# Deeper pipelining of the w2 preparation in the last attention group (buffers moved and doubled, loads and stores reordered) and an earlier schedule for the next chunk's attention outputs in the MLP loop

A Trainium2 kernel in raw Bass, reviewed for correctness before it was run.

## The reference

~~~python
import numpy as np
import jax
import jax.numpy as jnp
def _softmax(x, axis=-1):
    return jax.nn.softmax(x, axis=axis)
def _gelu(x):
    return jax.nn.gelu(x, approximate=True)
def _silu(x):
    return jax.nn.silu(x)
def _sigmoid(x):
    return jax.nn.sigmoid(x)
def _layernorm(x, axis=-1, eps=1e-05):
    m = jnp.mean(x, axis=axis, keepdims=True)
    v = jnp.var(x, axis=axis, keepdims=True)
    return (x - m) / jnp.sqrt(v + eps)
def _scatter_add(tgt, idx, src, axis=0):
    return tgt.at[idx].add(src)
def _segment_sum(src, seg, n):
    return jax.ops.segment_sum(src, seg, n)
kernel_name = 'mk_cond_seq_d1_seqx_r2_a3c5b6'
def setup_inputs(seed: int=0):
    np.random.seed(seed)
    _w = jnp.asarray
    def _rec_inputs():
        import jax
        import jax.numpy as jnp
        _rk = jax.random.key(seed)
        x = -0.0003482 + 1 * jax.random.normal(jax.random.fold_in(_rk, 1), (2, 2048, 576), jnp.float32)
        _lenS = 2048 - jax.random.randint(jax.random.fold_in(_rk, 7), (2,), 0, max(1, 2048 // 4) + 1, jnp.int32)
        _lenS2 = 2048 - jax.random.randint(jax.random.fold_in(_rk, 8), (2,), 0, max(1, 2048 // 4) + 1, jnp.int32)
        cond_1152 = 0.00257642 + 1.0011 * jax.random.normal(jax.random.fold_in(_rk, 11), (2, 576), jnp.float32)
        return (x, cond_1152)
    x, cond_1152 = _rec_inputs()
    def _L0_cond_setup():
        import jax, jax.numpy as jnp
        import numpy as np
        H = 576
        NH = 16
        HD = H // NH
        MLP = int(H * 4.0)
        EPS = 1e-06
        def _ln(z, scale=None):
            m = jnp.mean(z, axis=-1, keepdims=True)
            v = jnp.mean(jnp.square(z - m), axis=-1, keepdims=True)
            y = (z - m) * jax.lax.rsqrt(v + EPS)
            if scale is not None:
                y = y * scale
            return y
        key = jax.random.key(seed)
        ks = jax.random.split(key, 16)
        B, N = (16, 512)
        x = jax.random.normal(ks[0], (B, N, H), dtype=jnp.float32)
        c = jax.random.normal(ks[1], (B, H), dtype=jnp.float32)
        def xav(k, fan_in, fan_out):
            lim = np.sqrt(6.0 / (fan_in + fan_out))
            return jax.random.uniform(k, (fan_in, fan_out), jnp.float32, -lim, lim)
        w_mod = 0.02 * jax.random.normal(ks[2], (H, 6 * H), dtype=jnp.float32)
        b_mod = 0.02 * jax.random.normal(ks[3], (6 * H,), dtype=jnp.float32)
        w_qkv = xav(ks[4], H, 3 * H)
        b_qkv = jnp.zeros((3 * H,), jnp.float32)
        g_q = jnp.ones((HD,), jnp.float32)
        g_k = jnp.ones((HD,), jnp.float32)
        w_proj = xav(ks[5], H, H)
        b_proj = jnp.zeros((H,), jnp.float32)
        w1 = xav(ks[6], H, MLP)
        b1 = jnp.zeros((MLP,), jnp.float32)
        w2 = xav(ks[7], MLP, H)
        b2 = jnp.zeros((H,), jnp.float32)
        return dict(x=x, c=c, w_mod=w_mod, b_mod=b_mod, w_qkv=w_qkv, b_qkv=b_qkv, g_q=g_q, g_k=g_k, w_proj=w_proj, b_proj=b_proj, w1=w1, b1=b1, w2=w2, b2=b2)
    _L0_cond_all = _L0_cond_setup()
    _L0_cond_in = {k: v for k, v in _L0_cond_all.items() if k in ('w_mod', 'b_mod', 'w_qkv', 'b_qkv', 'g_q', 'g_k', 'w_proj', 'b_proj', 'w1', 'b1', 'w2', 'b2')}
    del _L0_cond_all
    return {'x': x, 'cond_1152': cond_1152, 'L0_cond_w_mod': _L0_cond_in['w_mod'], 'L0_cond_b_mod': _L0_cond_in['b_mod'], 'L0_cond_w_qkv': _L0_cond_in['w_qkv'], 'L0_cond_b_qkv': _L0_cond_in['b_qkv'], 'L0_cond_g_q': _L0_cond_in['g_q'], 'L0_cond_g_k': _L0_cond_in['g_k'], 'L0_cond_w_proj': _L0_cond_in['w_proj'], 'L0_cond_b_proj': _L0_cond_in['b_proj'], 'L0_cond_w1': _L0_cond_in['w1'], 'L0_cond_b1': _L0_cond_in['b1'], 'L0_cond_w2': _L0_cond_in['w2'], 'L0_cond_b2': _L0_cond_in['b2']}
def reference(x, cond_1152, L0_cond_w_mod, L0_cond_b_mod, L0_cond_w_qkv, L0_cond_b_qkv, L0_cond_g_q, L0_cond_g_k, L0_cond_w_proj, L0_cond_b_proj, L0_cond_w1, L0_cond_b1, L0_cond_w2, L0_cond_b2):
    import jax
    import jax.numpy as jnp
    def _L0_cond_ref(x, c, w_mod, b_mod, w_qkv, b_qkv, g_q, g_k, w_proj, b_proj, w1, b1, w2, b2):
        import jax, jax.numpy as jnp
        import numpy as np
        H = 576
        NH = 16
        HD = H // NH
        MLP = int(H * 4.0)
        EPS = 1e-06
        def _ln(z, scale=None):
            m = jnp.mean(z, axis=-1, keepdims=True)
            v = jnp.mean(jnp.square(z - m), axis=-1, keepdims=True)
            y = (z - m) * jax.lax.rsqrt(v + EPS)
            if scale is not None:
                y = y * scale
            return y
        B, N, _ = x.shape
        mod = jax.nn.swish(c) @ w_mod + b_mod
        sh_msa, sc_msa, g_msa, sh_mlp, sc_mlp, g_mlp = jnp.split(mod, 6, axis=1)
        xn = _ln(x) * (1 + sc_msa[:, None, :]) + sh_msa[:, None, :]
        qkv = xn @ w_qkv + b_qkv
        qkv = qkv.reshape(B, N, 3, NH, HD).transpose(2, 0, 3, 1, 4)
        q, k, v = (qkv[0], qkv[1], qkv[2])
        q = _ln(q, g_q)
        k = _ln(k, g_k)
        attn = jax.nn.softmax(jnp.einsum('bhqd,bhkd->bhqk', q, k) * HD ** (-0.5), axis=-1)
        o = jnp.einsum('bhqk,bhkd->bhqd', attn, v)
        o = o.transpose(0, 2, 1, 3).reshape(B, N, H) @ w_proj + b_proj
        x = x + g_msa[:, None, :] * o
        xn2 = _ln(x) * (1 + sc_mlp[:, None, :]) + sh_mlp[:, None, :]
        h = jax.nn.gelu(xn2 @ w1 + b1, approximate=True)
        x = x + g_mlp[:, None, :] * (h @ w2 + b2)
        return x
    x = _L0_cond_ref(x, cond_1152, L0_cond_w_mod, L0_cond_b_mod, L0_cond_w_qkv, L0_cond_b_qkv, L0_cond_g_q, L0_cond_g_k, L0_cond_w_proj, L0_cond_b_proj, L0_cond_w1, L0_cond_b1, L0_cond_w2, L0_cond_b2)
    return x
_drawn_inputs = setup_inputs
def setup_inputs(seed=0):
    import zlib
    import numpy as np
    out = dict(_drawn_inputs(seed))
    spreads = {'L0_cond_b_qkv': (0.0, 0.33),
     'L0_cond_g_q': (1.0, 0.6),
     'L0_cond_g_k': (1.0, 0.6),
     'L0_cond_b_proj': (0.0, 0.289),
     'L0_cond_b1': (0.0, 0.361),
     'L0_cond_b2': (0.0, 0.329)}
    factors = {'L0_cond_b_mod': 4.309}
    for name, (base, spread) in spreads.items():
        noise = np.random.default_rng([zlib.crc32(name.encode()), seed]).standard_normal(out[name].shape)
        drawn = base * np.exp(spread * noise) if base else spread * noise
        out[name] = jnp.asarray(drawn.astype(out[name].dtype))
    for name, factor in factors.items():
        out[name] = (out[name] * factor).astype(out[name].dtype)
    return out
~~~

## The kernel before

This version passed the check below.

Parts that the change does not touch are left out, as marked.

~~~python
import concourse.bass as bass
import numpy as np
from concourse import mybir
from collections import namedtuple
from contextlib import ExitStack
F32 = mybir.dt.float32
F16 = mybir.dt.float16
F32R = mybir.dt.float32r
BF16 = mybir.dt.bfloat16
I32 = mybir.dt.int32
ALU = mybir.AluOpType
ACT = mybir.ActivationFunctionType
AX = mybir.AxisListType
B, N, H = 2, 2048, 576
NH = 16
HD = H // NH
MLP = 4 * H
EPS = 1e-6
P = 128
KF = H // P
KT = H - KF * P
KC = KF + 1
CH = 512
TPC = CH // P
NCH = N // CH
NT = N // P
GH = 4
NG = NH // GH
GW = GH * HD
QK = 2 * GH
RW = HD + 1
HP = P // 2
SW = 3 * HD + 1
SP = 112
FT = MLP // P
PAIRS = FT // 2
RING, W1_BLOCKS = 4, 5
BLOCKS = W1_BLOCKS + 7
A_OF = (0, 1, 6, 5, 4, 2, 3)
B_OF = (3, 5, 0, 1, 6, 2, 4)
HALF = H // 2
BLOCK = FT * HALF
WS = 64.0
STEPS = NT // 2
UNITS = GH * NCH
LAG = 3
NP = 4
SPLIT = (4, 5, 6, 7)
SPLITS = len(SPLIT)
NZ, NL = 2, 4
VW = HP + RW
LOW_AT = LAG + 1
SAFE = 64.0
OT = 2
OS = 4 * 16
# ... lines 56 to 60 left out
class Start:
    AHEAD = 2
    SLICED = KC + 1
    COLS = 3 * GW
    def __init__(self, nc, ctx, keep, place, ps, wq, xhi, x, c, w_mod, b_mod, w_qkv, b_qkv, g_q, g_k, b2, gates_dram):
        sb = lambda n, s, d, at: place("st_" + n, s, d, at)
        sem = lambda n: ctx.enter_context(nc.semaphore("st_" + n))
# ... lines 68 to 235 left out
    def cut_high_tail(self, act, g):
# ... lines 237 to 243 left out
        act.activation(self.bias_hi[96:97], st[96:97, KC, :], ACT.Copy, scale=WS).then_inc(self.high, 1)
    def lower(self, out, src, hi):
        return self.nc.vector.scalar_tensor_tensor(out=out, in0=src, scalar=WS, in1=hi, op0=ALU.mult, op1=ALU.subtract)
    def cut_low(self, dve, g):
# ... lines 248 to 303 left out
def attention_mlp(nc, keep, place, x, c, w_mod, b_mod, w_qkv, b_qkv, g_q, g_k, b2, sums_dram, den_dram, rden_dram, mods_dram, out, halves,
                  w_proj, b_proj, w1, b1, w2, gates_dram):
    with ExitStack() as ctx:
        sem = lambda n: ctx.enter_context(nc.semaphore("at_" + n))
        xf = x.rearrange("b n h -> (b n) h")
        GROUPS = B * NG
        TILES = (GROUPS - 1) * NT
        STATS_IN, RSTD_IN, HATS_IN = NG - 4, NG - 3, NG - 2
        LATE_FROM = 9
        HOLE = 11 * P
        SINGLES_FROM = 4
        single_msq = sem('single_msq')
        EPS_BY_POOL = range(UNITS // 2 + 2, UNITS + 2)
        HAT_GROUPS, HAT_FIRST, HAT_TRIPLES, HAT_SPLIT = (HATS_IN, HATS_IN + 1), (0, 6, 10), (5, 3), 3
        PARTS = ((0, 0, 4, 2, 0), (1, 0, 4, 4, 1), (2, 0, 2, 5, 2), (2, 2, 4, 6, 3), (3, 0, 1, 7, 4), (3, 1, 2, 8, 4), (3, 2, 3, 9, 5), (3, 3, 4, 10, 5))
        RAWS, STORED = 10, (4, 4, 2, 2, 2, 2)
# ... lines 320 to 352 left out
        ps = ctx.enter_context(nc.psum_tensor("at_ps", [P, 8, 512], F32))
# ... lines 354 to 376 left out
        SLICED = NG
        SLICES = Mlp.SLICES
# ... lines 379 to 388 left out
        SPLIT_UNITS = (GROUPS - 1) * UNITS
# ... lines 390 to 412 left out
        def _(sp):
# ... lines 414 to 447 left out
            def store_sums(G, u):
                U = G * UNITS + u
# ... lines 450 to 467 left out
            def unit(G, u):
                U = G * UNITS + u
# ... lines 470 to 472 left out
                if G in HAT_GROUPS and u == 0:
                    sp.wait_ge(scores_ready, G * UNITS * STEPS)
                    both = start.later[G % 2][:, 2:6, HOLE // 2:HOLE // 2 + HALF]
                    sp.dma_start(both, bcast(mods_dram.rearrange("v (a n) -> (v a) n", a=2), 0, P)).then_inc(n_rows, 16)
                    load_hat(hat_in(G, 1)[1])
                if G == HATS_IN and u == LATE_FROM:
                    sp.wait_ge(scores_ready, (G * UNITS + UNITS // 2) * STEPS)
                    for i, row in enumerate((scale_row[1], shift_row[1])):
                        sp.dma_start(row, bcast(mods_dram.rearrange("v (a n) -> (v a) n", a=2)[2 * i:2 * i + 2], 0, P)).then_inc(n_rows, 16)
# ... lines 482 to 491 left out
                if G == 1 and u == 0:
                    sp.wait_ge(scores_ready, UNITS * STEPS)
                    sp.wait_ge(start.w_loaded, 16 * 8)
                    start.load_words(sp, 1)
                if G < GROUPS - 1:
                    sp.wait_ge(t_low, U + 2)
                    sp.wait_ge(t_high, 2 * U + 3)
                    if G in HAT_GROUPS and u == HOLE // P:
                        sp.wait_ge(n_turned, 32 * (HAT_FIRST[1] if G == HATS_IN else NT) + 32)
                    sp.dma_start_transpose(qkT[(G + 1) % 2][:, :, bass.ds(u * P, P)],
                                           tstk[:, :, :].rearrange("p e n -> p (e n)")).then_inc(t_stored, 16)
                if U == 0:
                    start.load_words(sp, 0)
                if U:
                    store_sums((U - 1) // UNITS, (U - 1) % UNITS)
                if G == STATS_IN and u >= UNITS // 2:
                    load_row(2 * u - UNITS + 1)
                if G == GROUPS - 2 and u == rest.DEN_IN:
                    rest.load_den(sp, 0)
                if G == GROUPS - 2 and u == UNITS - 1:
                    rest.store_rden(sp, 0)
                if G == GROUPS - 1:
                    if u == 0:
                        sp.wait_ge(w_stored, 32 * SLICES + 32)
                    rest.sync_early(sp, u)
                    rest.sync_blocks(sp, u)
                if r is not None:
                    sp.wait_ge(n_lo, r + 2)
                    if r + 1 not in (HAT_FIRST[2], NT):
                        load_hat(r + 1)
                    for part, whole in ((hat_hi, xhi), (hat_lo, xlo)):
                        sp.dma_start_transpose(whole[:, :, r * P:(r + 1) * P], part[hat_in(G, u)[2]]).then_inc(n_turned, 16)
            for G in range(GROUPS):
                for u in range(UNITS):
                    unit(G, u)
            store_sums(GROUPS - 1, UNITS - 1)
            sp.wait_ge(oT_stored, OS * (GROUPS * UNITS + OT))
            rest.sync(sp)
        @block.gpsimd
        def _(pool):
            def head(Hh):
# ... lines 533 to 536 left out
                else:
                    pool.wait_ge(exp_done, (Hh * NCH - 1) * STEPS + 3)
                if Hh >= 2:
                    pool.wait_ge(low_p_used, (Hh - 1) * NCH * SPLITS)
                rows = v32[:, part * NT + 2 * SPLIT[0]:part * NT + 2 * SPLIT[-1] + 2, h, :]
                pool.tensor_copy(vr[:, a, :, 0:RW], rows).then_inc(v_high, 1)
# ... lines 543 to 622 left out
        def _(act):
# ... lines 624 to 634 left out
            def keep_sums(U):
                act.wait_ge(low_p_used, splits_before(U))
                act.wait_ge(pv_done, U * STEPS + 1)
                act.wait_ge(oT_stored, (U + 1) * OS)
                act.copy(oT[:, :], acc[0:VW, ((U + 1) % 2) * CH:((U + 1) % 2 + 1) * CH]).then_inc(oT_ready, 1)
# ... lines 640 to 653 left out
            def unit(G, u):
                U = G * UNITS + u
                at_end = isinstance(u, int) and u == UNITS - 1
                first = isinstance(u, int) and U == 0
                X = U + 1
                tail, fresh = G < GROUPS - 1, G < GROUPS - 2 or (G == GROUPS - 2 and not at_end)
                row = (G % 2) * NT if at_end else ((G + 1) % 2) * NT + u + 1
                for s in range(STEPS):
                    n = U * STEPS + s
                    act.wait_ge(scores_ready, n + 1)
                    V, t = divmod(n - NP, STEPS)
                    if is_split(V, t):
# ... lines 666 to 796 left out
        def _(dve):
# ... lines 798 to 819 left out
            def round_p(U, s):
                n = split_number(U, s)
                dve.wait_ge(exp_done, U * STEPS + s + 3)
                if n >= NZ:
                    V, k = divmod(n - NZ, SPLITS)
                    dve.wait_ge(pv_done, V * STEPS + SPLIT[k] + 2)
                    dve.wait_ge(low_p_ready, n - NZ + 1)
                nc.vector.tensor_copy(pr[:, n % NZ, :], p[:, s % NP, :]).then_inc(rounded, 1)
            def low_p(U, s):
                n = split_number(U, s)
                dve.wait_ge(rounded, n + 1)
                if n >= NL:
                    dve.wait_ge(low_p_used, n - NL + 1)
                nc.vector.tensor_tensor(rest_of_p[:, n % NL, :], p[:, s % NP, :], pr[:, n % NZ, :].bitcast(F32), ALU.subtract).then_inc(low_p_ready, 1)
            def stats_row(G, u, s):
# ... lines 835 to 854 left out
            def unit(G, u):
                U = G * UNITS + u
                at_end = isinstance(u, int) and u == UNITS - 1
                first = isinstance(u, int) and U == 0
                X = U + 1
# ... lines 860 to 1054 left out
        def _(pe):
            def scores(G, U, h, qc, s):
                pe.wait_ge(exp_done, U * STEPS + s + 1)
                qk = qkT[G % 2]
                keys = P if on_whole(U, s) else HP
                for a in range(2):
                    for c in range(0, P, keys):
                        key = (2 * s + a) * P + c
                        last = nc.tensor.matmul(ps[c:c + keys, 2 * (s % 2) + a, :], qk[0:SW, GH + h, key:key + keys],
                                                qk[0:SW, h, qc * CH:(qc + 1) * CH], start=True, stop=True)
                last.then_inc(scores_ready, 1)
            def on_whole(U, s):
                V, t = divmod(U * STEPS + s - LAG, STEPS)
# ... lines 1068 to 1070 left out
            def sums(U, s):
                G, h = U // UNITS, U % UNITS // NCH
                pe.wait_ge(exp_done, U * STEPS + s + 3)
                for a in range(2):
                    last = nc.tensor.matmul(acc[a * HP:a * HP + RW, bank_of(U)], v32[:, (G % 2) * NT + 2 * s + a, h, :], p[:, s % NP, a * CH:(a + 1) * CH],
# ... lines 1076 to 1086 left out
            def sums_low(U, s):
                Hh, k, n = U // NCH, SPLIT.index(s), split_number(U, s)
                pe.wait_ge(low_p_ready, n + 1)
                for a in range(2):
                    last = nc.tensor.matmul(acc[a * HP:a * HP + RW, bank_of(U)], v16[:, Hh % 2, 2 * k + a, :], rest_of_p[:, n % NL, a * CH:(a + 1) * CH],
                                            start=False, stop=(s == STEPS - 1), skip_group_check=True)
                last.then_inc(low_p_used, 1)
            def tile_products(X, t, G, some):
                ops = list(split_products(xhi, xlo, wq, slice(t * P, (t + 1) * P), slice(None)))
# ... lines 1096 to 1209 left out
            for G in range(GROUPS):
                with pe.If(pe_unsafe > 0):
                    with pe.Fori(0, GH * NT) as n:
# ... lines 1213 to 1217 left out
                        else:
                            pe.wait_ge(t_stored, 16 * G * NT + 16)
                            pe.wait_ge(t_yn, G * UNITS + 1)
                        pe.wait_ge(exp_done, G * UNITS * STEPS + 2)
                        pe.wait_ge(g_max, g + 1)
                        for c in range(NCH):
# ... lines 1224 to 1244 left out
def w1_places(w1, k, f, n):
# ... lines 1246 to 1249 left out
    return tuple(of(side * KT, (side + 1) * KT, 2 * KF) for side in (odd, 1 - odd))
Halves = namedtuple("Halves", "wp w1 w2")
Ends = namedtuple("Ends", "t_mm t_yn t_stored scores_ready pv_done exp_done oT_ready oT_stored low_p_used all_splits")
class Mlp:
    UNITS_DONE = B * NG * UNITS
    TILES = (B * NG - 1) * NT
    CHUNKS = B * NCH
    DW = NH * N // P
    SLICES = KC + 1 + KC * 4
    DEN_IN, INVERT_IN = 12, 14
    MULTIPLY_IN, LOW_IN = ({u: k for k, u in enumerate(at)} for at in ((1, 3, 4, 5, 7), (2, 4, 5, 6, 8)))
    SUMS_AT = {2: 2, 4: 3, 5: 4}
    HIGH_IN = MULTIPLY_IN
    PROJECT_IN = {9 + i: i for i in range(TPC)}
    PROJECT_AT = (None, (0, 14), None, None, None, None, None, None)
    NORMAL_IN = {10 + i: i for i in range(TPC)}
    TURN_IN = 14
    TURN_AT, AFFINE_AT, LOW_X_AT = ({s: k for k, s in enumerate(at)} for at in ((0, 1, 3, 4, 6), (1, 2, 4, 5, 7), (2, 3, 5, 6)))
    ADD_AT, LOW_AT = ({j: k for k, j in enumerate(at)} for at in ((0, 2, 4, 5, 7), (1, 3, 5, 6, 8)))
    TURN_WITH = {2: (0, 1), 3: (2, 3), 4: (4,)}
    def __init__(self, nc, ctx, keep, place, ps, ends, x, sums_dram, den_dram, rden_dram, out, halves, b1, w2, gates_dram):
        sb = lambda n, s, d, at: place("ml_" + n, s, d, at)
        sem = lambda n: ctx.enter_context(nc.semaphore("ml_" + n))
        self.nc, self.keep, self.ps, self.ends = nc, keep, ps, ends
        self.xf = x.rearrange("b n h -> (b n) h")
        self.outf = out.rearrange("b n h -> (b n) h")
        self.sums_dram, self.den_dram, self.rden_dram, self.gates_dram = sums_dram, den_dram, rden_dram, gates_dram
        self.halves, self.b1, self.w2 = halves, b1, w2
        self.wp = sb("wp", [P, 10, H], F16, 0)
        self.ring = sb("ring", [P, RING, BLOCK], F16, 11520)
        self.ohi = sb("ohi", [P, KC, CH], F16, 52992)
        self.olo = sb("olo", [P, KC, CH], F16, 58112)
        held = sb("held", [P, 2 * 3 * CH], F32, 63232)
        self.tok = held[:, 0:TPC * KC * P].rearrange("p (i n) -> p i n", i=TPC)
        self.slot = held[:, :].rearrange("p (s v n) -> p s v n", s=2, v=3)
        self.xhi = sb("xhi", [P, KC, CH], F16, 75520)
        self.xlo = sb("xlo", [P, KC, CH], F16, 80640)
        self.aff = sb("aff", [P, 2, CH], F32, 85760)
        self.gates = sb("gates", [P, B, 3, H], F32, 89856)
        self.part = sb("part", [P, 2, H], F32, 103680)
        self.x1 = sb("x1", [P, 2 * TPC, H], F32, 108288)
        self.hid = sb("hid", [P, 7, PAIRS, 2, CH // 2], F16, 126720)
        self.g32 = sb("g32", [P, 2, 2 * CH], F32, 191232)
        self.mix = sb("mix", [P, 5, CH // 2], F32, 199424)
        self.corner = sb("corner", [P, 2, HALF], F32, 204544)
        self.den = [sb(f"den{b}", [P, 2 * self.DW], F32, 207104) for b in range(B)]
        self.w2_in = sb("w2_in", [P, 2, 4, HALF], F32, 176384)
        self.w2_mix = sb("w2_mix", [P, 5, HALF], F32, 185600)
        self.w2_hi = sb("w2_hi", [P, 7, HALF], F16, 191360)
        self.w2_lo = sb("w2_lo", [P, 7, HALF], F16, 195392)
        self.stats = sb("stats", [P, TPC, 2, 6], F32, 209152)
        self.mv = sb("mv", [P, TPC, 2], F32, 209344)
        self.rstd = sb("rstd", [P, 2, TPC], F32, 209376)
        self.b1col = sb("b1col", [P, FT], F32, 209408)
        self.held_loaded, self.x_loaded, self.stored = [sem("held_loaded0"), sem("held_loaded1")], sem("x_loaded"), sem("stored")
        self.den_loaded, self.rden_ready, self.rden_stored = sem("den_loaded"), sem("rden"), sem("rden_stored")
        self.added, self.den_added = sem("added"), sem("den_added")
        self.o_ready, self.ohi_ready, self.olo_ready = sem("o"), sem("ohi"), sem("olo")
        self.pair_ready, self.pair_taken, self.x1_ready = sem("pair"), sem("pair_taken"), sem("x1r")
        self.stats_ready, self.mv_ready, self.var_ready, self.rstd_ready, self.y_ready, self.x1b_ready = (
            sem("stats"), sem("mv"), sem("var"), sem("rstd"), sem("y"), sem("x1b"))
        self.xt_ready, self.aff_ready, self.xhi_ready, self.xlo_ready = (
# ... lines 1312 to 1315 left out
        self.ring_loaded = [sem(f"ring_loaded{n}") for n in range(RING)]
        self.w2_in_loaded, self.w2_step, self.w2_stored = (sem("w2_" + n) for n in ("in_loaded", "step", "stored"))
        self.gates_loaded, self.b1_loaded = sem("gates_loaded"), sem("b1_loaded")
        self.blank, self.wp_loaded = sem("blank"), sem("wp_loaded")
# ... lines 1320 to 1343 left out
    def credits(self):
        for n, (s_, credit) in enumerate(((self.stored, 16), (self.gelu_done, 2), (self.xlo_ready, 1))):
            self.nc.vector.memset(self.keep.gate[:, 24 + n:25 + n], 0.0).then_inc(s_, credit)
    def load_sums(self, sp, J, ks):
        for k in ks:
            rows = P if k < KF else KT
# ... lines 1350 to 1363 left out
    def load_wp(self, sp):
        wp, rows = self.wp, lambda half, r0, r1: self.halves.wp[half, r0:r1, :]
        for half in range(2):
            sp.dma_start(wp[:, half * KF:(half + 1) * KF, :], rows(half, 0, KF * P).rearrange("(k p) n -> p k n", p=P)).then_inc(self.wp_loaded, 16)
            sp.dma_start(wp[half * KT:(half + 1) * KT, 8, :], rows(half, KF * P, H)).then_inc(self.wp_loaded, 16)
        sp.wait_ge(self.blank, 1)
        sp.dma_start(wp[0:KT, 9, :], rows(0, KF * P, H)).then_inc(self.wp_loaded, 16)
        for half, row in ((0, 64), (1, 96)):
            sp.dma_start(wp[row:row + 1, 9, :], rows(half, H, H + 1)).then_inc(self.wp_loaded, 16)
    def load_block(self, sp, J, b):
        n = J * BLOCKS + b
# ... lines 1375 to 1379 left out
        if b < W1_BLOCKS:
            width = min(FT - 4 * b, 4) * (2 * KF + 1) * P
            src = self.halves.w1.rearrange("p f a s n -> p (f a s n)")[:, b * 4 * (2 * KF + 1) * P:b * 4 * (2 * KF + 1) * P + width]
        else:
            width, src = BLOCK, self.halves.w2[B_OF[b - W1_BLOCKS]].rearrange("p j h n -> p (j h n)")
        sp.dma_start(self.ring[:, slot, 0:width], src).then_inc(self.ring_loaded[slot], 16)
    def block_used(self, sp, J, b):
        if b < W1_BLOCKS:
            sp.wait_ge(self.up_ready, J * FT + min(4 * b + 4, FT))
        else:
            sp.wait_ge(self.m_done, J * 7 + b - W1_BLOCKS + 1)
    def block(self, pe, J, b):
        n = J * BLOCKS + b
        pe.wait_ge(self.ring_loaded[n % RING], 16 * (n // RING + 1))
        return self.ring[:, n % RING, :]
    def sync_blocks(self, sp, u):
        if 1 <= u <= PAIRS:
            sp.wait_ge(self.w2_step, 4 * u)
            for half, part in enumerate((self.w2_hi, self.w2_lo)):
                sp.dma_start(self.halves.w2[:, :, u - 1, half, :].rearrange("m p n -> p m n"), part[:, :, :]).then_inc(self.w2_stored, 16)
        if u < PAIRS:
            if u == 0:
                sp.wait_ge(self.ends.low_p_used, self.ends.all_splits)
            if u >= 2:
                sp.wait_ge(self.w2_step, 4 * u - 4)
            for k in range(2):
                f = u + k * PAIRS
                sp.dma_start(self.w2_in[:, u % 2, 2 * k:2 * k + 2, :].rearrange("p a n -> p (a n)"), self.w2[f * P:(f + 1) * P, :]).then_inc(self.w2_in_loaded, 16)
    def vector_blocks(self, dve, u, s):
        if not 1 <= u <= PAIRS:
            return
        nc, j = self.nc, u - 1
        w, mix, hi, lo = self.w2_in[:, j % 2, :, :], self.w2_mix, self.w2_hi, self.w2_lo
        if s == 0:
            dve.wait_ge(self.w2_in_loaded, 32 * j + 32)
            if j == 0:
                dve.wait_ge(self.ends.low_p_used, self.ends.all_splits)
            nc.vector.tensor_tensor(mix[:, 0:2, :], w[:, 0:2, :], w[:, 2:4, :], ALU.subtract)
            nc.vector.tensor_tensor(mix[:, 2:4, :], bcast(w[:, 0, :], 1, 2), w[:, 1:4:2, :], ALU.add)
            nc.vector.tensor_tensor(mix[:, 4, :], w[:, 2, :], w[:, 3, :], ALU.add).then_inc(self.w2_step, 1)
        if s == 2:
            if j:
                dve.wait_ge(self.w2_stored, 32 * j)
            dve.wait_ge(self.w2_step, 4 * j + 1)
            nc.vector.tensor_scalar(hi[:, 0:5, :], mix[:, :, :], WS, None, ALU.mult)
            nc.vector.tensor_scalar(hi[:, 5:7, :], w[:, 0:4:3, :], WS, None, ALU.mult).then_inc(self.w2_step, 1)
        if s == 4:
            dve.wait_ge(self.w2_step, 4 * j + 2)
            nc.vector.scalar_tensor_tensor(out=lo[:, 0:5, :], in0=mix[:, :, :], scalar=WS, in1=hi[:, 0:5, :], op0=ALU.mult, op1=ALU.subtract).then_inc(self.w2_step, 1)
            nc.vector.scalar_tensor_tensor(out=lo[:, 5:7, :], in0=w[:, 0:4:3, :], scalar=WS, in1=hi[:, 5:7, :], op0=ALU.mult, op1=ALU.subtract).then_inc(self.w2_step, 1)
    def load_den(self, sp, b):
        for part in range(2):
            sp.dma_start(self.den[b][:, part * self.DW:(part + 1) * self.DW], self.den_half(self.den_dram[part], b)).then_inc(self.den_loaded, 16)
    def store_rden(self, sp, b):
        sp.wait_ge(self.rden_ready, b + 1)
        sp.dma_start(self.den_half(self.rden_dram, b), self.den[b][:, self.DW:2 * self.DW]).then_inc(self.rden_stored, 16)
    def sync_early(self, sp, u):
        ends = self.ends
        if u == 0:
            sp.wait_ge(ends.t_mm, self.TILES)
            sp.wait_ge(ends.t_stored, 16 * self.TILES + 16)
            sp.wait_ge(ends.scores_ready, (self.UNITS_DONE - UNITS) * STEPS)
            sp.wait_ge(self.rden_stored, 16)
            self.load_sums(sp, 0, (0, 1))
            self.load_wp(sp)
        if u == 1:
            sp.wait_ge(ends.pv_done, (self.UNITS_DONE - UNITS) * STEPS + 1)
            self.load_x(sp, 0)
            sp.dma_start(self.gates[:, :, :, :].rearrange("p b v n -> p (b v n)"), bcast(self.gates_dram, 0, P)).then_inc(self.gates_loaded, 16)
            with self.nc.allow_non_contiguous_dma(reason="a short vector"):
                for odd in range(2):
                    sp.dma_start(self.b1col.rearrange("p (f a) -> p f a", a=2)[:, :, odd],
                                 self.b1[odd * PAIRS * P:(odd + 1) * PAIRS * P].rearrange("(f p) -> p f", p=P)).then_inc(self.b1_loaded, 16)
        if u in self.SUMS_AT:
            self.load_sums(sp, 0, (self.SUMS_AT[u],))
# ... lines 1455 to 1457 left out
        if u == UNITS - 1:
            sp.wait_ge(self.xt_ready, KC)
            self.load_sums(sp, 1, (0, 1))
    def sync(self, sp):
        quarter = lambda J, a, h: (self.outf[J * CH + a * CH // 2:J * CH + (a + 1) * CH // 2, h * HALF:(h + 1) * HALF].rearrange("(i p) n -> p i n", p=P),
                                   self.x1[:, (J % 2) * TPC + 2 * a:(J % 2) * TPC + 2 * a + 2, h * HALF:(h + 1) * HALF])
        def store(J):
            sp.wait_ge(self.out_ready, 4 * (J + 1))
            sp.dma_start(self.outf[J * CH:(J + 1) * CH, :].rearrange("(i p) n -> p i n", p=P),
                         self.x1[:, (J % 2) * TPC:(J % 2 + 1) * TPC, :]).then_inc(self.stored, 16)
        sp.wait_ge(self.ends.pv_done, self.UNITS_DONE * STEPS + 1)
        sp.wait_ge(self.w2_stored, 32 * PAIRS)
        self.load_den(sp, 1)
        for J in range(self.CHUNKS):
            more = J + 1 < self.CHUNKS
            if J:
                store(J - 1)
            if more:
                self.load_x(sp, J + 1)
                self.load_sums(sp, J + 1, (2,))
            self.load_block(sp, J, 4)
            if more:
                self.load_sums(sp, J + 1, (3,))
            self.load_block(sp, J, 5)
            if more:
                self.load_sums(sp, J + 1, (4,))
            if J == 0:
                self.store_rden(sp, 1)
                sp.wait_ge(self.rden_stored, 16 * B)
            for b in range(6, BLOCKS):
                self.load_block(sp, J, b)
            if more:
                self.load_block(sp, J + 1, 0)
                if J + 2 < self.CHUNKS:
                    sp.wait_ge(self.xt_ready, (J + 2) * KC)
                    self.load_sums(sp, J + 2, (0, 1))
                for b in range(1, RING):
                    self.load_block(sp, J + 1, b)
        last = self.CHUNKS - 1
        for n, (a, h) in enumerate(((1, 0), (0, 1), (1, 1), (0, 0))):
            sp.wait_ge(self.out_ready, 4 * last + n + 1)
            sp.dma_start(*quarter(last, a, h)).then_inc(self.stored, 16)
# ... lines 1500 to 1510 left out
    def gpsimd(self, pool):
        pool.wait_ge(self.gates_loaded, 16)
        for J in range(self.CHUNKS):
# ... lines 1514 to 1518 left out
            if J == 0:
                pool.wait_ge(self.ends.pv_done, self.UNITS_DONE * STEPS + 1)
            pool.wait_ge(self.y_ready, J + 1)
            for i in range(TPC):
                row = self.x1[:, (J % 2) * TPC + i, :]
                last = pool.tensor_tensor(row, row, self.gates[:, J // NCH, 2, :], ALU.add)
            last.then_inc(self.x1b_ready, 1)
    def high_o(self, act, J, k):
        act.wait_ge(self.o_ready, J * KC + k + 1)
        act.copy(self.ohi[:, k, :], self.total(k)).then_inc(self.ohi_ready, 1)
# ... lines 1529 to 1545 left out
    def scalar(self, act):
# ... lines 1547 to 1553 left out
        def high(J, j):
            n = J * PAIRS + j
            act.wait_ge(self.gelu_done, 2 * n + 2 + 2)
            act.copy(self.hid[:, 5:7, j, 0, :], self.quarters(n)[:, 0:4:3, :]).then_inc(self.hhi_ready, 1)
            act.wait_ge(self.mixed, 3 * n + 1)
            act.copy(self.hid[:, 0:2, j, 0, :], self.mix[:, 0:2, :]).then_inc(self.hhi_ready, 1)
            act.wait_ge(self.mixed, 3 * n + 3)
            act.copy(self.hid[:, 2:5, j, 0, :], self.mix[:, 2:5, :]).then_inc(self.hhi_ready, 1)
        def take(J, idx, out, rows, quarters):
            if rows:
                act.wait_ge(self.x1_ready, rows)
            if quarters:
                act.wait_ge(self.out_ready, quarters)
            act.wait_ge(self.m_done, 7 * J + idx + 1)
            act.copy(out, self.m_banks(idx)).then_inc(self.m_copied, 1)
        act.wait_ge(self.b1_loaded, 32)
        act.wait_ge(self.w2_stored, 32 * PAIRS)
        for J in range(self.CHUNKS):
            more = J + 1 < self.CHUNKS
            for j in range(PAIRS):
                gelu(J, 2 * j)
                gelu(J, 2 * j + 1)
                high(J, j)
                if more and j in self.ADD_AT:
                    self.high_o(act, J + 1, self.ADD_AT[j])
            take(J, 0, self.part[:, 1, :].rearrange("p (i n) -> p i n", i=2), TPC * (J + 2) if more else TPC * (J + 1), 4 * J)
            take(J, 1, self.corner[:, :, :], 0, 4 * J)
            if more:
                for k in self.TURN_WITH[2]:
                    self.affine(act, J + 1, k)
            take(J, 3, self.corner[:, :, :], 0, 4 * J + 1)
            if more:
                for k in self.TURN_WITH[3] + self.TURN_WITH[4]:
                    self.affine(act, J + 1, k)
    def add_o(self, dve, J, k):
        dve.wait_ge(self.held_loaded[k % 2], 16 * (self.per_chunk[k % 2] * J + self.so_far[k]))
        self.nc.vector.tensor_tensor(self.total(k), self.total(k), self.slot[:, k % 2, 1, :], ALU.add).then_inc(self.added, 1)
    def multiply_o(self, dve, J, k):
        dve.wait_ge(self.added, J * KC + k + 1)
        self.nc.vector.tensor_tensor(self.total(k), self.total(k), self.slot[:, k % 2, 2, :], ALU.mult).then_inc(self.o_ready, 1)
    def low_o(self, dve, J, k):
        rows = P if k < KF else KT
        dve.wait_ge(self.ohi_ready, J * KC + k + 1)
# ... lines 1597 to 1602 left out
    def vector_early(self, dve, u, s):
        if u == 0 and s == 2:
            dve.wait_ge(self.ends.t_mm, self.TILES)
            self.nc.vector.memset(self.wp[64:P, 9, :], 0.0).then_inc(self.blank, 1)
            self.nc.vector.memset(self.olo[64:P, KF, :], 1.0)
# ... lines 1608 to 1654 left out
    def vector(self, dve):
# ... lines 1656 to 1681 left out
        def hidden(J, j):
# ... lines 1683 to 1685 left out
            if n:
                dve.wait_ge(self.hlo_ready, 3 * n)
            nc.vector.tensor_tensor(mix[:, 0:2, :], q[:, 0:2, :], bcast(q[:, 3, :], 1, 2), ALU.add).then_inc(self.mixed, 1)
            nc.vector.tensor_tensor(mix[:, 2:4, :], q[:, 1:3, :], q[:, 0:4:3, :], ALU.subtract).then_inc(self.mixed, 1)
            nc.vector.tensor_tensor(mix[:, 4, :], q[:, 0, :], q[:, 2, :], ALU.add).then_inc(self.mixed, 1)
            dve.wait_ge(self.hhi_ready, 3 * n + 1)
            nc.vector.tensor_tensor(hid[:, 5:7, j, 1, :], q[:, 0:4:3, :], hid[:, 5:7, j, 0, :], ALU.subtract).then_inc(self.hlo_ready, 1)
            dve.wait_ge(self.hhi_ready, 3 * n + 2)
            nc.vector.tensor_tensor(hid[:, 0:2, j, 1, :], mix[:, 0:2, :], hid[:, 0:2, j, 0, :], ALU.subtract).then_inc(self.hlo_ready, 1)
            dve.wait_ge(self.hhi_ready, 3 * n + 3)
            nc.vector.tensor_tensor(hid[:, 2:5, j, 1, :], mix[:, 2:5, :], hid[:, 2:5, j, 0, :], ALU.subtract).then_inc(self.hlo_ready, 1)
        def down(J, turn):
            u, v = (self.part[:, n, :].rearrange("p (i n) -> p i n", i=2) for n in range(2))
# ... lines 1699 to 1730 left out
            finish(c, 8, 0, 1)
            low_x(4)
            dve.wait_ge(self.m_done, done + 6)
            fold(u, u, M(5), ALU.add)
            finish(u, 10, 1, 1)
            dve.wait_ge(self.m_done, done + 7)
            fold(v, v, M(6), ALU.add)
            finish(v, 12, 0, 0)
        dve.wait_ge(self.ends.oT_stored, OS * (self.UNITS_DONE + OT))
        dve.wait_ge(self.w2_stored, 32 * PAIRS)
        for J in range(self.CHUNKS):
            more = J + 1 < self.CHUNKS
            for j in range(PAIRS):
                hidden(J, j)
                if J == 0 and j == PAIRS // 2:
                    self.invert_den(dve, 1)
                if more and j in self.ADD_AT:
                    self.add_o(dve, J + 1, self.ADD_AT[j])
                    self.multiply_o(dve, J + 1, self.ADD_AT[j])
                if more and j in self.LOW_AT:
                    self.low_o(dve, J + 1, self.LOW_AT[j])
            if more:
                project(J + 1, TPC + TPC * J)
            down(J, more)
    def turn_y(self, pe, J, ks):
        pe.wait_ge(self.y_ready, J + 1)
        for k in ks:
            if k >= 2 or J:
                pe.wait_ge(self.aff_ready, J * KC + k - 1 if k >= 2 else J * KC)
            for i in range(TPC):
                last = self.nc.tensor.transpose(self.tr_bank(k)[:, i * P:(i + 1) * P], self.tok[:, i, k * P:(k + 1) * P], self.keep.ident[:, :])
            last.then_inc(self.xt_ready, 1)
    def tensor_early(self, pe, u, s):
        if u in self.PROJECT_IN and self.PROJECT_AT[s]:
            i, (n0, n1) = self.PROJECT_IN[u], self.PROJECT_AT[s]
            ops = list(split_products(self.ohi, self.olo, self.wp, slice(i * P, (i + 1) * P), slice(0, H)))
            if n0 == 0:
                if i == 0:
                    pe.wait_ge(self.olo_ready, KC)
                    pe.wait_ge(self.wp_loaded, 16 * 7)
                    pe.wait_ge(self.ends.t_yn, self.TILES + 1)
                else:
                    pe.wait_ge(self.pair_taken, i)
# ... lines 1774 to 1784 left out
    def tensor(self, pe):
# ... lines 1786 to 1795 left out
        def project(J, r0):
# ... lines 1797 to 1799 left out
            for i in range(TPC):
                if J == 1 and i == 1:
                    pe.wait_ge(ends.oT_ready, self.UNITS_DONE + OT)
                by_token(i, r0 + i, split_products(self.ohi, self.olo, self.wp, slice(i * P, (i + 1) * P), slice(0, H)))
        def up(J):
# ... lines 1805 to 1819 left out
            if J == 0:
                pe.wait_ge(ends.exp_done, self.UNITS_DONE * STEPS + 2)
            for f in range(0, FT - 2, 4):
                m = J * FT + f
# ... lines 1824 to 1836 left out
        def down(J, turn):
            for idx in range(7):
# ... lines 1839 to 1849 left out
                for j in range(PAIRS):
                    if idx == 0:
                        pe.wait_ge(self.hlo_ready, 3 * (J * PAIRS + j + 1))
                    h = self.hid[:, A_OF[idx], j, :, :]
                    for i in range(2):
# ... lines 1855 to 1867 left out
class Keep:
    def __init__(self, ctx, nc):
        sb = lambda n, s, d: ctx.enter_context(nc.sbuf_tensor(n, s, d))
# ... lines 1871 to 1880 left out
def dit_block(nc, x, c, w_mod, b_mod, w_qkv, b_qkv, g_q, g_k, w_proj, b_proj, w1, b1, w2, b2, out, o_dram, gates_dram):
    sums_dram = nc.dram_tensor("head_sums", (2, B * NCH, H, CH), F32, kind="Internal").ap()
    den_dram = nc.dram_tensor("head_den", (2, B * NCH, NH, CH), F32, kind="Internal").ap()
    rden_dram = nc.dram_tensor("head_rden", (B * NCH, NH, CH), F32, kind="Internal").ap()
    mods_dram = nc.dram_tensor("mod_rows", (2, H), F32, kind="Internal").ap()
    halves = Halves(nc.dram_tensor("w_proj_halves", (2, H + 1, H), F16, kind="Internal").ap(),
                    nc.dram_tensor("w1_halves", (P, FT // 2, 2, 2 * KF + 1, P), F16, kind="Internal").ap(),
                    nc.dram_tensor("w2_halves", (7, P, FT // 2, 2, HALF), F16, kind="Internal").ap())
    with ExitStack() as ctx:
        keep = Keep(ctx, nc)
        def place(name, shape, dtype, at):
            with ExitStack() as one:
                if at:
                    one.enter_context(nc.sbuf_tensor(name + "_below", [P, at // 4], F32))
                return one.enter_context(nc.sbuf_tensor(name, shape, dtype))
        attention_mlp(nc, keep, place, x, c, w_mod, b_mod, w_qkv, b_qkv, g_q, g_k, b2, sums_dram, den_dram, rden_dram, mods_dram, out, halves,
                      w_proj, b_proj, w1, b1, w2, gates_dram)
_INS = ["x", "cond_1152"] + ["L0_cond_" + n for n in
        ("w_mod", "b_mod", "w_qkv", "b_qkv", "g_q", "g_k", "w_proj", "b_proj", "w1", "b1", "w2", "b2")]
def kernel(**inputs):
# ... lines 1901 to 1905 left out
    for name in _INS:
        a = _np.ascontiguousarray(inputs[name])
        arrays[f"in_{name}"] = a
        args.append(nc.dram_tensor(f"in_{name}", a.shape, mybir.dt.from_np(a.dtype), kind="ExternalInput").ap())
    out = nc.dram_tensor("out_0", (B, N, H), F32, kind="ExternalOutput").ap()
    o_dram = nc.dram_tensor("attention_out", (B, N, H), F32, kind="Internal").ap()
    gates_dram = nc.dram_tensor("gates_row", (B * 3 * H,), F32, kind="Internal").ap()
# ... lines 1913 to 1915 left out
~~~

## The change

The w2 preparation in the last attention group becomes a two-deep pipeline. `w2_in` moves to the space of the MLP's `xhi`/`xlo` so that its first load waits only for the previous group's scores, the hi/lo results get two slots in `w2_parts`, and each store is issued one unit later, so neither the sync queue nor VectorE waits on a fresh transfer. In the MLP loop the first two head-sum slices of the next chunk are added and normalised before the hidden pairs begin, and the first of them is fully cut. The other slices move to earlier pairs, and their loads are issued sooner.

~~~diff
--- before.py
+++ after.py
@@ -501,8 +501,10 @@
                     sp.dma_start_transpose(qkT[(G + 1) % 2][:, :, bass.ds(u * P, P)],
                                            tstk[:, :, :].rearrange("p e n -> p (e n)")).then_inc(t_stored, 16)
                 if U == 0:
                     start.load_words(sp, 0)
+                if G == GROUPS - 1:
+                    rest.sync_blocks(sp, u)
                 if U:
                     store_sums((U - 1) // UNITS, (U - 1) % UNITS)
                 if G == STATS_IN and u >= UNITS // 2:
                     load_row(2 * u - UNITS + 1)
@@ -513,9 +515,8 @@
                 if G == GROUPS - 1:
                     if u == 0:
                         sp.wait_ge(w_stored, 32 * SLICES + 32)
                     rest.sync_early(sp, u)
-                    rest.sync_blocks(sp, u)
                 if r is not None:
                     sp.wait_ge(n_lo, r + 2)
                     if r + 1 not in (HAT_FIRST[2], NT):
                         load_hat(r + 1)
@@ -1264,9 +1265,9 @@
     PROJECT_AT = (None, (0, 14), None, None, None, None, None, None)
     NORMAL_IN = {10 + i: i for i in range(TPC)}
     TURN_IN = 14
     TURN_AT, AFFINE_AT, LOW_X_AT = ({s: k for k, s in enumerate(at)} for at in ((0, 1, 3, 4, 6), (1, 2, 4, 5, 7), (2, 3, 5, 6)))
-    ADD_AT, LOW_AT = ({j: k for k, j in enumerate(at)} for at in ((0, 2, 4, 5, 7), (1, 3, 5, 6, 8)))
+    ADD_AT, LOW_AT = {1: 2, 2: 3, 4: 4}, {0: 1, 2: 2, 3: 3, 5: 4}
     TURN_WITH = {2: (0, 1), 3: (2, 3), 4: (4,)}
     def __init__(self, nc, ctx, keep, place, ps, ends, x, sums_dram, den_dram, rden_dram, out, halves, b1, w2, gates_dram):
         sb = lambda n, s, d, at: place("ml_" + n, s, d, at)
         sem = lambda n: ctx.enter_context(nc.semaphore("ml_" + n))
@@ -1292,12 +1293,11 @@
         self.g32 = sb("g32", [P, 2, 2 * CH], F32, 191232)
         self.mix = sb("mix", [P, 5, CH // 2], F32, 199424)
         self.corner = sb("corner", [P, 2, HALF], F32, 204544)
         self.den = [sb(f"den{b}", [P, 2 * self.DW], F32, 207104) for b in range(B)]
-        self.w2_in = sb("w2_in", [P, 2, 4, HALF], F32, 176384)
-        self.w2_mix = sb("w2_mix", [P, 5, HALF], F32, 185600)
-        self.w2_hi = sb("w2_hi", [P, 7, HALF], F16, 191360)
-        self.w2_lo = sb("w2_lo", [P, 7, HALF], F16, 195392)
+        self.w2_in = sb("w2_in", [P, 2, 4, HALF], F32, 75520)
+        self.w2_mix = sb("w2_mix", [P, 5, HALF], F32, 176384)
+        self.w2_parts = sb("w2_parts", [P, 2, 2, 7, HALF], F16, 182144)
         self.stats = sb("stats", [P, TPC, 2, 6], F32, 209152)
         self.mv = sb("mv", [P, TPC, 2], F32, 209344)
         self.rstd = sb("rstd", [P, 2, TPC], F32, 209376)
         self.b1col = sb("b1col", [P, FT], F32, 209408)
@@ -1392,41 +1392,46 @@
         n = J * BLOCKS + b
         pe.wait_ge(self.ring_loaded[n % RING], 16 * (n // RING + 1))
         return self.ring[:, n % RING, :]
     def sync_blocks(self, sp, u):
-        if 1 <= u <= PAIRS:
-            sp.wait_ge(self.w2_step, 4 * u)
-            for half, part in enumerate((self.w2_hi, self.w2_lo)):
-                sp.dma_start(self.halves.w2[:, :, u - 1, half, :].rearrange("m p n -> p m n"), part[:, :, :]).then_inc(self.w2_stored, 16)
         if u < PAIRS:
             if u == 0:
-                sp.wait_ge(self.ends.low_p_used, self.ends.all_splits)
+                sp.wait_ge(self.ends.scores_ready, (self.UNITS_DONE - UNITS) * STEPS)
             if u >= 2:
                 sp.wait_ge(self.w2_step, 4 * u - 4)
             for k in range(2):
                 f = u + k * PAIRS
                 sp.dma_start(self.w2_in[:, u % 2, 2 * k:2 * k + 2, :].rearrange("p a n -> p (a n)"), self.w2[f * P:(f + 1) * P, :]).then_inc(self.w2_in_loaded, 16)
+        j = u - 2
+        if 0 <= j < PAIRS:
+            sp.wait_ge(self.w2_step, 4 * j + 4)
+            for half in range(2):
+                sp.dma_start(self.halves.w2[:, :, j, half, :].rearrange("m p n -> p m n"), self.w2_parts[:, j % 2, half, :, :]).then_inc(self.w2_stored, 16)
     def vector_blocks(self, dve, u, s):
         if not 1 <= u <= PAIRS:
             return
         nc, j = self.nc, u - 1
-        w, mix, hi, lo = self.w2_in[:, j % 2, :, :], self.w2_mix, self.w2_hi, self.w2_lo
+        w, mix = self.w2_in[:, j % 2, :, :], self.w2_mix
+        hi, lo = self.w2_parts[:, j % 2, 0, :, :], self.w2_parts[:, j % 2, 1, :, :]
         if s == 0:
             dve.wait_ge(self.w2_in_loaded, 32 * j + 32)
             if j == 0:
                 dve.wait_ge(self.ends.low_p_used, self.ends.all_splits)
+            else:
+                dve.wait_ge(self.w2_step, 4 * j)
             nc.vector.tensor_tensor(mix[:, 0:2, :], w[:, 0:2, :], w[:, 2:4, :], ALU.subtract)
             nc.vector.tensor_tensor(mix[:, 2:4, :], bcast(w[:, 0, :], 1, 2), w[:, 1:4:2, :], ALU.add)
             nc.vector.tensor_tensor(mix[:, 4, :], w[:, 2, :], w[:, 3, :], ALU.add).then_inc(self.w2_step, 1)
         if s == 2:
-            if j:
-                dve.wait_ge(self.w2_stored, 32 * j)
+            if j >= 2:
+                dve.wait_ge(self.w2_stored, 32 * j - 32)
             dve.wait_ge(self.w2_step, 4 * j + 1)
             nc.vector.tensor_scalar(hi[:, 0:5, :], mix[:, :, :], WS, None, ALU.mult)
             nc.vector.tensor_scalar(hi[:, 5:7, :], w[:, 0:4:3, :], WS, None, ALU.mult).then_inc(self.w2_step, 1)
         if s == 4:
             dve.wait_ge(self.w2_step, 4 * j + 2)
             nc.vector.scalar_tensor_tensor(out=lo[:, 0:5, :], in0=mix[:, :, :], scalar=WS, in1=hi[:, 0:5, :], op0=ALU.mult, op1=ALU.subtract).then_inc(self.w2_step, 1)
+        if s == 6:
             nc.vector.scalar_tensor_tensor(out=lo[:, 5:7, :], in0=w[:, 0:4:3, :], scalar=WS, in1=hi[:, 5:7, :], op0=ALU.mult, op1=ALU.subtract).then_inc(self.w2_step, 1)
     def load_den(self, sp, b):
         for part in range(2):
             sp.dma_start(self.den[b][:, part * self.DW:(part + 1) * self.DW], self.den_half(self.den_dram[part], b)).then_inc(self.den_loaded, 16)
@@ -1472,16 +1477,14 @@
             more = J + 1 < self.CHUNKS
             if J:
                 store(J - 1)
             if more:
+                self.load_sums(sp, J + 1, (2, 3))
                 self.load_x(sp, J + 1)
-                self.load_sums(sp, J + 1, (2,))
             self.load_block(sp, J, 4)
             if more:
-                self.load_sums(sp, J + 1, (3,))
+                self.load_sums(sp, J + 1, (4,))
             self.load_block(sp, J, 5)
-            if more:
-                self.load_sums(sp, J + 1, (4,))
             if J == 0:
                 self.store_rden(sp, 1)
                 sp.wait_ge(self.rden_stored, 16 * B)
             for b in range(6, BLOCKS):
@@ -1569,8 +1572,11 @@
         act.wait_ge(self.b1_loaded, 32)
         act.wait_ge(self.w2_stored, 32 * PAIRS)
         for J in range(self.CHUNKS):
             more = J + 1 < self.CHUNKS
+            if more:
+                self.high_o(act, J + 1, 0)
+                self.high_o(act, J + 1, 1)
             for j in range(PAIRS):
                 gelu(J, 2 * j)
                 gelu(J, 2 * j + 1)
                 high(J, j)
@@ -1739,17 +1745,22 @@
         dve.wait_ge(self.ends.oT_stored, OS * (self.UNITS_DONE + OT))
         dve.wait_ge(self.w2_stored, 32 * PAIRS)
         for J in range(self.CHUNKS):
             more = J + 1 < self.CHUNKS
+            if more:
+                for k in range(2):
+                    self.add_o(dve, J + 1, k)
+                    self.multiply_o(dve, J + 1, k)
+                self.low_o(dve, J + 1, 0)
             for j in range(PAIRS):
                 hidden(J, j)
                 if J == 0 and j == PAIRS // 2:
                     self.invert_den(dve, 1)
+                if more and j in self.LOW_AT:
+                    self.low_o(dve, J + 1, self.LOW_AT[j])
                 if more and j in self.ADD_AT:
                     self.add_o(dve, J + 1, self.ADD_AT[j])
                     self.multiply_o(dve, J + 1, self.ADD_AT[j])
-                if more and j in self.LOW_AT:
-                    self.low_o(dve, J + 1, self.LOW_AT[j])
             if more:
                 project(J + 1, TPC + TPC * J)
             down(J, more)
     def turn_y(self, pe, J, ks):
~~~

## The check

The check is the build for the chip, then a run in the instruction-level simulator with its race detector on. The run must end, and the outputs must be finite and agree with the reference within bounds. The ways it can end:

A. it passes
B. a data race: two accesses to the same memory (SBUF, PSUM or DRAM) that nothing orders, a PSUM bank conflict among them
C. a semaphore race: a wait that different increments can meet, or an increment or clear that is not ordered with a wait and can change what the wait sees
D. deadlock or hang: instructions wait on each other for ever, whether the build finds the cycle, the simulator stops, or the run times out
E. NaN or inf turns up in an output or on the way
F. wrong values: finite, but they differ from the reference by more than the check allows
G. a read of memory that was never written or still holds another tile's data, or an access out of bounds
H. the build refuses the kernel: no space, an operand or instruction that the hardware rules do not allow, or a check of the builder such as low-precision accumulation
I. the chip stops the program with an error

## The review, before the run

**Placement.** `w2_in` is 2·4·288·4 = 9216 bytes at 75520..84736, over MLP `xhi` and the first four slices of `xlo`. These are first written around unit 14 (`TURN_IN`). The last `w2_in` read is at unit 9, s = 6, and the normalisation and `y_ready` follow on VectorE. `w2_mix` covers 176384..182144 and `w2_parts` 182144..198272, inside the old scratch area 176384..199424. `hid` and `g32` reuse that area only after `w2_stored >= 32 * PAIRS`.

**What lived at 75520 before.** The allocations are not shown. SP waits `scores_ready >= 896`, so PE is past every score of group 6 and past the tile products before them. SP also waited for the last `t_low`/`t_high` in unit (6,15). A `qkT[0]` or x operand there would be safe. This is some residual risk.

**w2 data flow, by count.** `w2_step` gains 4 per job.
- Load u waits 4u-4, so job u-2 has left its slot.
- Store j waits 4j+4.
- The new `dve.wait_ge(self.w2_step, 4 * j)` protects `w2_mix`.
- The `lo[:, 5:7]` cut at s = 6 is covered by the s = 4 wait.
- Stores run at u = 2..10, nine jobs, 288 increments. The counts close.

**Semaphores of the w2 pipeline.** This deserves the least trust. Before, load j followed `w2_step >= 4j`. Job j-1 had then finished, and it had itself waited for its own load, so only one job's increments were ever outstanding on `w2_in_loaded`.

Now loads 0 and 1 have no such link. Load 0 is issued in SP unit 0. Load 1 is issued at the top of unit 1, where neither `u == 0` nor `u >= 2` applies. Nothing visible on SP in between waits on `w2_in_loaded`.

Four transfers of +16 can therefore be in flight when VectorE executes `dve.wait_ge(self.w2_in_loaded, 32 * j + 32)` with j = 0. One half of job 0 plus one half of job 1 also makes 32. Later jobs repeat this: load u waits only for job u-2, so job u-1's load may still be outstanding.

`w2_stored` has the same shape. Job j waits `32 * j - 32`, meaning jobs 0..j-2. The store of job j-1 needs only `w2_step >= 4j`, reached before job j starts. For j = 2 the wait is 32, and the stores of jobs 0 and 1 can both be open.

The Trainium skill's DMA page says completion is not FIFO on one issuing engine and asks for one semaphore per in-flight slot. The rest of the kernel does this: `held_loaded` has two, `ring_loaded` has `RING`, and SP waits `start.w_loaded` before the next `load_words`. The w2 pair is now double buffered on one semaphore each. In simulated time the older transfer probably lands first, so values would be right, but no line orders it.

**MLP loop.**
- Order of k: adds run 0,1 before the loop, then 2,3,4 at j = 1,2,4. Low cuts run 0 before the loop, then 1,2,3,4 at j = 0,2,3,5. ScalarE cuts 0,1, then 2,3,4. The counts of `added`, `o_ready`, `ohi_ready` and `olo_ready` stay in sequence.
- Cycles: VectorE's `low_o(0)` waits for `high_o(0)`, which needs only `multiply_o(0)`. SP's slice 3 load should need `low_o(1)` after `hidden(J,0)`, whose w1 block is already loaded. Slice 4 needs `low_o(2)` at j = 2 and is used at j = 4. No cycle found.
- Reuse of `ohi`/`olo`: by the preamble both engines have passed work that follows the previous projection on PE.
- `held` against `tok`: SP still waits `xt_ready` before loading slices 0 and 1.

**Numerics and shapes.** The arithmetic is unchanged, and `w2_parts[:, j % 2, half, :, :]` matches the [P, 7, 288] store. No uninitialised read was found.

Chances: A 0.22, B 0.10, C 0.59, D 0.03, E 0.01, F 0.02, G 0.01, H 0.01, I 0.01

Forecast: C

## The result

The version failed with a semaphore race.

~~~text
SemaphoreRace: SP (I-1420) increments semaphore 244:ml_w2_in_loaded from 32 to 48 and is not ordered after DVE (I-15071)'s wait for it >= 32, which can be met by SP (I-1390) (incremented it to 16), SP (I-1391) (incremented it to 32) and also by SP (I-1391) (incremented it to 32) and this update: on hardware the wait may pass after either.
~~~

## The repair

A later version passed the same check. Against the failing version:

~~~diff
--- before.py
+++ after.py
@@ -1390,26 +1390,26 @@
             sp.wait_ge(self.m_done, J * 7 + b - W1_BLOCKS + 1)
     def block(self, pe, J, b):
         n = J * BLOCKS + b
         pe.wait_ge(self.ring_loaded[n % RING], 16 * (n // RING + 1))
         return self.ring[:, n % RING, :]
     def sync_blocks(self, sp, u):
         if u < PAIRS:
             if u == 0:
                 sp.wait_ge(self.ends.scores_ready, (self.UNITS_DONE - UNITS) * STEPS)
-            if u >= 2:
-                sp.wait_ge(self.w2_step, 4 * u - 4)
+            else:
+                sp.wait_ge(self.w2_step, 4 * u - 3)
             for k in range(2):
                 f = u + k * PAIRS
                 sp.dma_start(self.w2_in[:, u % 2, 2 * k:2 * k + 2, :].rearrange("p a n -> p (a n)"), self.w2[f * P:(f + 1) * P, :]).then_inc(self.w2_in_loaded, 16)
         j = u - 2
         if 0 <= j < PAIRS:
-            sp.wait_ge(self.w2_step, 4 * j + 4)
+            sp.wait_ge(self.w2_step, min(4 * j + 6, 4 * PAIRS))
             for half in range(2):
                 sp.dma_start(self.halves.w2[:, :, j, half, :].rearrange("m p n -> p m n"), self.w2_parts[:, j % 2, half, :, :]).then_inc(self.w2_stored, 16)
     def vector_blocks(self, dve, u, s):
         if not 1 <= u <= PAIRS:
             return
         nc, j = self.nc, u - 1
         w, mix = self.w2_in[:, j % 2, :, :], self.w2_mix
         hi, lo = self.w2_parts[:, j % 2, 0, :, :], self.w2_parts[:, j % 2, 1, :, :]
         if s == 0:
~~~

## Which parts matter

Each of these was run through the same check:

- only the part of the repair at lines 1399 to 1400 (from `if u >= 2:`) of the failing version: failed with a semaphore race ("SemaphoreRace: DVE (I-15123) waits for semaphore $246 ml_w2_stored >= 32, which can be met by SP (I-1439) (incremented it to 16), SP (I-1440) (incremented it to 32) and also by SP (I-1440) (incremented it to 32), SP (I-1457) (incremented it to 48): on hardware the wait may pass after either.")
- only the part of the repair at lines 1406 to 1406 (from `sp.wait_ge(self.w2_step, 4 * j + 4)`) of the failing version: failed with a semaphore race, as before

## Why

The fault is that `w2_in_loaded` and `w2_stored` each count the transfers of two jobs in flight, and the waits compare plain totals.

**What kept the old version safe.** In unit u, SP first ran the store branch with `sp.wait_ge(self.w2_step, 4 * u)` and only then issued load u. Each job adds 4 to `w2_step`, so job u-1 was finished and VectorE had passed that job's wait on `w2_in_loaded`. The old `w2_stored` wait, 32j, covered every store up to job j-1, and store j followed the end of job j. On both semaphores one job was outstanding at a time.

**What the change removed.** Load u now comes first, and the store is delayed to `j = u - 2`. The strongest `w2_step` wait left before load u is this guard:

`if u >= 2:` / `sp.wait_ge(self.w2_step, 4 * u - 4)`

It proves that job u-2 is finished. That protects the slot `w2_in[:, u % 2]`, but says nothing about job u-1's wait. At u = 1 no `w2_step` wait is left at all, because j is -1 and the store branch is skipped.

**The message.** Load 0 is two transfers of 16 (I-1390 and I-1391), giving 16 and 32. Load 1 begins with I-1420, from 32 to 48. Job 0 waits `32 * j + 32` = 32. Nothing orders I-1420 after that wait, so I-1391 and I-1420 together can meet it while I-1390 is still open.

**The second race.** Store j waited `4 * j + 4`, which only says that job j is done. Job 2 waits `32 * j - 32` = 32, meaning store 0. Store 1 needs `w2_step` >= 8, reached before job 2 starts, so stores 0 and 1 can both be open. The run with only the load part repaired reports this: I-1440 and I-1457 can meet the wait for 32 in place of I-1439 and I-1440.

**The repair.**
- `sp.wait_ge(self.w2_step, 4 * u - 3)` equals 4(u-1)+1, the first increment of job u-1. That increment follows job u-1's wait for 32u, so every earlier load has landed and its wait has passed. Being larger than 4u-4, it still protects the slot. The `else` extends it to u = 1.
- `min(4 * j + 6, 4 * PAIRS)` equals 4(j+1)+2, the second increment of job j+1, made after that job's wait for 32j on `w2_stored` (job 1, behind store 0, has no such wait). Store 1 needs 10, which comes after job 2's wait for 32. The `min` applies only to store 8, which has no job 9 behind it. The `w2_stored` waits after that ask for all 288 increments, so they are unambiguous.

Both parts are needed. The load part alone failed on `w2_stored`. The store part alone failed with a semaphore race as before. Together they passed. They cure the race by ordering each increment after the wait it could falsely meet. One semaphore per slot parity would be another way (not run).

The rest of the change is untouched by the repair and passed with it: the moved buffers, the second slot in `w2_parts`, the s = 6 split, the `w2_mix` wait, the `ADD_AT`/`LOW_AT` schedule and the `load_sums` order. The evidence does not settle whether the transfers ever finish out of order in the simulator, or how much overlap the stricter waits give up.

## On a chip

It could do harm on a chip. The Trainium skill's DMA page says that two DMAs in flight on one semaphore can satisfy a wait early, and that stale partitions were seen on trn2 for this reason. By the code, job j could then read parts of `w2_in` that have not landed, or overwrite a `w2_parts` slot that a store is still reading. No run on a chip is shown.

## The review in hindsight

The review forecast C and was right. The deciding step was comparing the two schedules by count. Before the change, load j followed `w2_step >= 4j`. Afterwards "loads 0 and 1 have no such link", so the wait for 32 at j = 0 can be met by "One half of job 0 plus one half of job 1", which is the pairing the tool reports.

It also found the second race with the right numbers: "For j = 2 the wait is 32, and the stores of jobs 0 and 1 can both be open." The run with only the load part repaired failed on exactly that.

The areas where it found no fault (buffer placement, with a stated residual risk, the slice order of the MLP loop, the absence of a cycle) are not touched by the repair, and the repaired version passed.

There is no real flaw in the argument.

## What to carry to other kernels

When a buffer goes from one transfer in flight to two, check its completion semaphore as well as its slot. A guard that frees the slot (job u-2 done) is weaker than the one a shared counter needs (job u-1's wait already passed). For each wait on a DMA counter, list every transfer that may have been issued by then and ask whether a different mix of them, parts of transfers included, reaches the same total. Then either order the later issue after that wait or give each in-flight slot its own semaphore, repeat the check, and do this for loads and stores separately, since here each raced by itself.
